# A change to a kernel

A Trainium2 kernel in Tile. Each change is traced through the code before it is run; then its result is given, and at the end why.

## The inputs

The reference program's inputs, by name, type and shape:

~~~text
L0_attn_src: float32 [4, 1024, 128]
L0_attn_ln1_g: float32 [128]
L0_attn_ln1_b: float32 [128]
L0_attn_ln2_g: float32 [128]
L0_attn_ln2_b: float32 [128]
L0_attn_W1: float32 [128, 512]
L0_attn_b1: float32 [512]
L0_attn_W2: float32 [512, 128]
L0_attn_b2: float32 [128]
L0_ffn_gate_w: float32 [8, 128]
L0_ffn_w1: float32 [8, 512, 128]
L0_ffn_b1: float32 [8, 512]
L0_ffn_w2: float32 [8, 128, 512]
L0_ffn_b2: float32 [8, 128]
L0_ffn_sw1: float32 [512, 128]
L0_ffn_sb1: float32 [512]
L0_ffn_sw2: float32 [128, 512]
L0_ffn_sb2: float32 [128]
L0_c: float32 [4, 128]
L0_wmod: float32 [128, 768]
~~~

## The kernel

This version passes the check below. Parts that the changes do not touch are left out, as marked.

~~~python
from contextlib import ExitStack
import concourse.bass as bass
import concourse.tile as tile
from concourse import mybir
from concourse._compat import with_exitstack
# ... lines 6 to 11 stand in the diff
P = 128
D = 128
B, S = 4, 1024
H, DH = 16, 8
W = 32
QT_N = 64
F = 512
# ... lines 19 to 24 stand in the diff
EPS = 1e-5
MASKED = -1e9
@with_exitstack
def adaln_layer(
    ctx: ExitStack,
    tc: tile.TileContext,
    x,
    ln1_g,
    ln1_b,
    ln2_g,
    ln2_b,
    ffw1,
    ffb1,
# ... lines 38 to 46 stand in the diff
    out,
):
    nc = tc.nc
    cp = ctx.enter_context(tc.tile_pool(name="const", bufs=1))
    def const(name, shape, dtype=F32):
        return cp.tile(shape, dtype, tag=name, name=name)
    one = ctx.enter_context(tc.tile_pool(name="one", bufs=1))
    two = ctx.enter_context(tc.tile_pool(name="two", bufs=2))
    small = ctx.enter_context(tc.tile_pool(name="small", bufs=3))
    xr = const("xr", [P, NT, D])
    x_v = x.rearrange("b (t p) d -> b p t d", p=P)
    out_v = out.rearrange("b (t p) d -> b p t d", p=P)
    def load_x(b, half):
        t0 = b * TPB + half * BT
        nc.sync.dma_start(xr[:, t0 : t0 + BT, :], x_v[b][:, half * BT : (half + 1) * BT, :])
    ct = const("ct", [P, B])
    nc.sync.dma_start(ct, c_t)
    load_x(0, 0)
    wm = two.tile([P, 6 * D], F32, tag="ex", name="wm", bufs=3)
    nc.sync.dma_start(wm, wmod)
    load_x(0, 1)
    col = lambda v: v.rearrange("(d one) -> d one", one=1)
    g1t = const("g1t", [P, 1])
    nc.sync.dma_start(g1t, col(ln1_g))
    b1t = const("b1t", [P, 1])
    nc.sync.dma_start(b1t, col(ln1_b))
    gb2 = const("gb2", [B, 2, D])
    nc.sync.dma_start(gb2[:, 0, :], ln2_g.partition_broadcast(B))
    nc.sync.dma_start(gb2[:, 1, :], ln2_b.partition_broadcast(B))
    g1 = const("g1", [P, D])
    nc.sync.dma_start(g1, ln1_g.partition_broadcast(P))
    b1f = const("b1f", [P, D])
    nc.sync.dma_start(b1f, ln1_b.partition_broadcast(P))
    fb2 = const("fb2", [P, D])
    nc.sync.dma_start(fb2, ffb2.partition_broadcast(P))
    f1 = const("f1", [P, F])
    nc.sync.dma_start(f1, ffw1)
    f2 = const("f2", [P, NF, D])
    nc.sync.dma_start(f2, ffw2.rearrange("(c p) d -> p c d", p=P))
    fb1 = const("fb1", [P, NF])
    nc.sync.dma_start(fb1, ffb1)
    gate = const("gate", [P, E])
    nc.sync.dma_start(gate, gate_t)
# ... lines 90 to 104 stand in the diff
        [P, 512], F32, tag="shared", name="shared_bank"
    )
# ... lines 107 to 113 stand in the diff
        return pss.tile(shape or [P, 512], F32, tag="bank", name=name)
    def bcast(v, n=BT):
        return v.unsqueeze(1).to_broadcast([P, n, D])
    sc = const("sc", [P, B])
    nc.scalar.activation(sc, ct, AF.Silu)
    ident = const("ident", [P, P])
    make_identity(nc, ident)
    nhalf = const("nhalf", [P, BT])
    nc.gpsimd.memset(nhalf, -0.5)
    identb = const("identb", [P, P], BF16)
    nc.vector.tensor_copy(identb, ident)
    blk = const("blk", [P, 4])
    nc.vector.tensor_reduce(
        blk, ident.rearrange("p (g j d) -> p j g d", j=4, d=DH), AX.XY, ALU.max
    )
    RQ = QT_N + 3 * H
    seed = const("seed", [RQ, 3, P], BF16)
    shifts = [const(f"shift{v}", [RQ, H, P], BF16) for v in range(3)]
    starts_of = (0, -W, -2 * W)
    def make_seed():
        nc.gpsimd.memset(seed, 0.0)
        for part in range(3):
            nc.gpsimd.affine_select(
                out=seed[QT_N:RQ, 0, 0:H], in_=seed[QT_N:RQ, 0, 0:H], pattern=[[-1, H]],
                compare_op=ALU.not_equal, fill=1.0, base=-H * part, channel_multiplier=1,
            )
        for v, d in enumerate(starts_of):
            rows = seed[0:QT_N, v, :]
            for sign in (1, -1):
                nc.gpsimd.affine_select(
                    out=rows, in_=rows, pattern=[[sign, P]], compare_op=ALU.is_ge,
                    fill=MASKED, base=W + sign * d, channel_multiplier=-sign,
                )
    def spread_seed(v, copy):
        rows = seed[0:QT_N, v, :].unsqueeze(1).to_broadcast([QT_N, H, P])
        heads_rows = seed[QT_N:RQ, 0, 0:H].unsqueeze(2).to_broadcast([3 * H, H, P])
        copy(shifts[v][0:QT_N, :, :], rows)
        copy(shifts[v][QT_N:RQ, :, :], heads_rows)
    masks = [const(f"maskl{v}", [P, 2, QT_N], BF16) for v in range(3)]
    def make_mask(v):
        ml = masks[v]
        nc.gpsimd.memset(ml, 0.0)
        for qi, d in enumerate(((0, -W), (-W, -W), (-W, -2 * W))[v]):
            for sign in (1, -1):
                nc.gpsimd.affine_select(
                    out=ml[:, qi, :], in_=ml[:, qi, :], pattern=[[-sign, QT_N]],
                    compare_op=ALU.is_ge, fill=MASKED, base=W + sign * d, channel_multiplier=sign,
                )
    v9s = [const(f"v9{i}", [P, TPB, H, DH + 1]) for i in range(2)]
    we = const("we", [P, NT, E + 1])
# ... lines 164 to 169 stand in the diff
    spread_seed(0, nc.scalar.copy)
    stats = {}
    def measure(src, tag):
        st = small.tile([P, BT, 6], F32, tag="st", name=f"st_{tag}")
        mv = small.tile([P, BT, 2], F32, tag="mv", name=f"mv_{tag}")
        rs = small.tile([P, BT], F32, tag="rs", name=f"rs_{tag}")
        for t in range(BT):
            nc.vector.bn_stats(st[:, t, :], src[:, t, :])
        for t in range(BT):
            nc.vector.bn_aggr(mv[:, t, :], st[:, t, :])
        nc.gpsimd.tensor_scalar(rs, mv[:, :, 1], EPS, None, ALU.add)
        nc.gpsimd.tensor_tensor(rs, rs, nhalf, ALU.pow)
        stats[tag] = mv, rs
    def apply(dst, src, tag):
        mv, rs = stats.pop(tag)
        for t in range(BT):
# ... lines 186 to 193 stand in the diff
    modt = const("modt", [P, 4, B])
    mod = const("mod", [P, B, 5, D])
    early = one.tile([P, NF * BT * P], F32, tag="hf", name="early")[0:B, :]
    raw = early[:, 0 : 6 * D].rearrange("b (a d) -> b a d", d=D)
    rows = early[:, 6 * D : 11 * D].rearrange("b (a d) -> b a d", d=D)
    pick = early[:, 11 * D : 15 * D].rearrange("b (a d) -> b a d", d=D)
    signs = one.tile([P, BT * P], F32, tag="x1t", name="signs")[0:B, :]
    signs = signs.rearrange("b (s a d) -> b s a d", s=2, d=D)
    def modulation_columns():
        pm = bank("pmt")
        for k, a in enumerate((0, 1, 3, 4)):
            nc.tensor.matmul(
                pm[:, k * B : (k + 1) * B], lhsT=wm[:, a * D : (a + 1) * D], rhs=sc,
                start=True, stop=True,
            )
        pm = pm[:, 0 : 4 * B].rearrange("p (k b) -> p k b", b=B)
        nc.vector.tensor_copy(modt, pm)
        for k in (1, 3):
            nc.vector.tensor_scalar(modt[:, k, :], modt[:, k, :], 1.0, None, ALU.add)
    def modulation_rows():
        for half in range(2):
            pm = bank(f"pmr{half}")[0:B, 0 : 3 * D]
            nc.tensor.matmul(
                pm, lhsT=sc, rhs=wm[:, half * 3 * D : (half + 1) * 3 * D], start=True, stop=True
            )
            nc.scalar.copy(raw[:, 3 * half : 3 * half + 3, :].rearrange("b a d -> b (a d)"), pm)
# ... lines 220 to 222 left out
        nc.vector.tensor_scalar(neg, g, 0.0, None, ALU.is_lt)
        nc.vector.scalar_tensor_tensor(pos, g, 0.25, pos, ALU.max, ALU.mult)
        nc.vector.scalar_tensor_tensor(neg, g, -0.25, neg, ALU.min, ALU.mult)
        nc.vector.tensor_tensor(pos, pos, neg, ALU.add)
        nc.vector.tensor_scalar(rows[:, 0, :], raw[:, 1, :], 1.0, None, ALU.add)
        nc.vector.tensor_copy(rows[:, 1, :], raw[:, 0, :])
        for k in range(2):
            nc.vector.tensor_tensor(rows[:, 2 + k, :], pos[:, 0, :], gb2[:, k, :], ALU.mult)
        nc.vector.tensor_copy(rows[:, 4, :], pos[:, 1, :])
        nc.vector.tensor_copy(pick, ident[0:B, 0:B].unsqueeze(2).to_broadcast([B, B, P]))
    def modulation_spread(b):
        for k0, n in ((0, 3), (3, 2)):
            pm = bank(f"pms{b}_{k0}")[:, 0 : n * D]
            nc.tensor.matmul(
                pm, lhsT=pick[:, b, :], rhs=rows[:, k0 : k0 + n, :].rearrange("b a d -> b (a d)"),
                start=True, stop=True,
            )
            nc.scalar.copy(mod[:, b, k0 : k0 + n, :].rearrange("p a d -> p (a d)"), pm)
    heads = {}
    normed = {}
    def half_of(b, half):
        t0 = b * TPB + half * BT
        return xr[:, t0 : t0 + BT, :]
    def measure_x(b, half):
        measure(half_of(b, half), f"a{b}_{half}")
    def apply_x(b, half):
        if (b, half) == (0, 1):
            n4 = two.tile([P, BT, D], F32, tag="y", name="n4_0_1")
        else:
            n4 = one.tile([P, BT, D], F32, tag="n4", name=f"n4_{b}_{half}")
        apply(n4, half_of(b, half), f"a{b}_{half}")
        normed[b, half] = n4
    def keys(b, half):
        if half == 0:
            heads[b] = (
                two.tile([P, S], F32, tag="kt", name=f"kt{b}"),
                two.tile([P, 4, S], F32, tag="ks", name=f"ks{b}"),
                two.tile([P, 2 * TPB - 2, H, DH + 1], F32, tag="win", name=f"win{b}"),
            )
        kt, ks, _ = heads[b]
        cols = slice(half * BT * P, (half + 1) * BT * P)
        turned(
            kt[:, cols], normed[b, half], modt[:, 1, b : b + 1], modt[:, 0, b : b + 1],
            f"pk{b}_{half}",
        )
    def spread_keys(b, half, j):
        kt, ks, _ = heads[b]
        cols = slice(half * BT * P, (half + 1) * BT * P)
        if j < 2:
            nc.vector.tensor_scalar(ks[:, j, cols], kt[:, cols], blk[:, j : j + 1], None, ALU.mult)
        else:
            nc.scalar.activation(ks[:, j, cols], kt[:, cols], AF.Copy, scale=blk[:, j : j + 1])
    def make_v(b, half):
        n4 = normed.pop((b, half))
        v9 = v9s[b % 2]
        split = lambda v: v.rearrange("p t (h d) -> p t h d", d=DH)
        nc.gpsimd.tensor_tensor(n4, n4, bcast(mod[:, b, 0, :]), ALU.mult)
        nc.gpsimd.tensor_tensor(
            v9[:, half * BT : (half + 1) * BT, :, 0:DH], split(n4), split(bcast(mod[:, b, 1, :])),
            ALU.add,
        )
        if half:
            wins = heads[b][2].rearrange("p (t i) h d -> p i t (h d)", i=2)
            vf = v9.rearrange("p t h d -> p t (h d)")
            n = TPB - 1
            nc.sync.dma_start(wins[0 : P - W, 0, :, :], vf[W:P, 0:n, :])
            nc.sync.dma_start(wins[P - W : P, 0, :, :], vf[0:W, 1:TPB, :])
            nc.sync.dma_start(wins[0:W, 1, :, :], vf[P - W : P, 0:n, :])
            nc.sync.dma_start(wins[W:P, 1, :, :], vf[0 : P - W, 1:TPB, :])
    def window(t, qi):
        return min(max(t * P + qi * QT_N - W, 0), S - P)
    def variant(t):
        return 0 if t == 0 else 2 if t == TPB - 1 else 1
    nms, nqs, exps, pos = {}, {}, {}, {}
    def scores(i):
        b, t = divmod(i, TPB)
        kt, ks, _ = heads[b]
        nm = small.tile([P, H], F32, tag="nm", name=f"nm{i}")
        ps = [psb.tile([P, 2, 4, P], F32, tag="big", name=f"s_{i}_{gp}") for gp in range(2)]
        for g in range(4):
            nc.tensor.matmul(
                ps[g // 2][:, g % 2, :, :],
                lhsT=masks[variant(t)].rearrange("p a q -> p (a q)"),
                rhs=identb.unsqueeze(1).to_broadcast([P, 4, P]),
                start=True, stop=False, skip_group_check=True,
            )
        for qi in range(2):
            q0, k0 = t * P + qi * QT_N, window(t, qi)
            for g in range(4):
                rows = slice(32 * g, 32 * (g + 1))
                nc.tensor.matmul(
                    ps[g // 2][qi * QT_N : (qi + 1) * QT_N, g % 2, :, :],
                    lhsT=kt[rows, q0 : q0 + QT_N], rhs=ks[rows, :, k0 : k0 + P],
                    start=False, stop=True, skip_group_check=True,
                )
        for gp in range(2):
            nc.vector.tensor_reduce(
                nm[:, 8 * gp : 8 * gp + 8].rearrange("p (g j) -> p g j", g=2),
                ps[gp], AX.X, ALU.max, negate=True,
            )
        parts = npads[i % 2][:, QT_N:RQ].rearrange("p (s h) -> p s h", s=3)
        rest = small.tile([P, H], F32, tag="rest", name=f"rest{i}")
# ... lines 325 to 328 left out
    def maxima(i):
        pq = shared_bank[0:RQ, 320 + 64 * (i % 2) : 384 + 64 * (i % 2)].bitcast(BF16)
        nc.tensor.transpose(pq, npads[i % 2], identb)
        nqs[i] = two.tile([RQ, P], BF16, tag="nq", name=f"nq{i}")
        nc.scalar.copy(nqs[i], pq)
    def exponentials(i):
        b, t = divmod(i, TPB)
        kt, ks, _ = heads[b]
        nq = nqs.pop(i)
        ps = [psb.tile([P, 2, 4, 2, QT_N], F32, tag="big", name=f"st_{i}_{gp}") for gp in range(2)]
        for h in range(H):
            g, j = divmod(h, 4)
# ... lines 341 to 354 left out
        for qi in range(2):
            q0, k0 = t * P + qi * QT_N, window(t, qi)
            for g in range(4):
                rows = slice(32 * g, 32 * (g + 1))
                nc.tensor.matmul(
                    ps[g // 2][:, g % 2, :, qi, :],
                    lhsT=kt[rows, k0 : k0 + P], rhs=ks[rows, :, q0 : q0 + QT_N],
# ... lines 362 to 364 left out
    def evaluate(i, gp):
        ex = two.tile([P, 2, 4, 2, QT_N], F32, tag="ex", name=f"ex_{i}_{gp}", bufs=3)
        nc.scalar.activation(ex, exps[i][gp], AF.Exp)
        exps[i, gp] = ex
    blocks = {}
    def values(i, quarter):
        b, t = divmod(i, TPB)
        _, _, win = heads[b]
        v9 = v9s[b % 2]
        if quarter == 0:
            pos[i] = shared_bank[:, 160 * (i % 2) : 160 * (i % 2) + H * (DH + 1)].rearrange(
# ... lines 376 to 378 left out
        gp, g2 = divmod(quarter, 2)
        for j in range(4):
            h = 4 * quarter + j
            for qi in range(2):
                w = 2 * t + qi
                edge = w == 0 or w == 2 * TPB - 1
                v = v9[:, t, h, :] if edge else win[:, w - 1, h, :]
# ... lines 386 to 388 left out
                    start=True, stop=True, skip_group_check=True,
                )
        if quarter < 3:
            return
        if i % BT == 0:
            blocks[i // BT] = two.tile([P, BT, D], F32, tag="y", name=f"y{i // BT}")
        y = blocks[i // BT][:, i % BT, :].rearrange("p (h d) -> p h d", d=DH)
        rd = small.tile([P, H], F32, tag="rd", name=f"rd{i}")
        nc.vector.reciprocal(rd, o[:, :, DH])
        nc.vector.tensor_tensor(y, o[:, :, 0:DH], rd.unsqueeze(2).to_broadcast([P, H, DH]), ALU.mult)
        nc.gpsimd.tensor_tensor(y, y, v9[:, t, :, 0:DH], ALU.add)
    kept = {}
    def x_of(m):
        return xr[:, m * BT : (m + 1) * BT, :]
    def mod_of(m, k):
        return mod[:, m * BT // TPB, k, :]
    def measure_y(m):
        measure(blocks[m], f"b{m}")
    def apply_y(m):
# ... lines 408 to 417 stand in the diff
        hf = one.tile([P, NF, BT * P], F32, tag="hf", name=f"hf_{m}")
        kept[m] = x1, x1t, hf
    def widen(m, c):
        x1, x1t, hf = kept[m]
# ... lines 422 to 427 stand in the diff
        for t in range(BT):
            for c in range(NF):
                nc.tensor.matmul(
                    pg[:, t, :], lhsT=hf[:, c, t * P : (t + 1) * P], rhs=f2[:, c, :],
                    start=c == 0, stop=c == NF - 1,
                )
        kept[m] = x1, pg
    def add_ff(m):
        x1, pg = kept[m]
        nc.vector.tensor_tensor(x1, x1, pg, ALU.add)
    def measure_ff(m):
        measure(kept[m][0], f"c{m}")
    def apply_ff(m):
        x1, _ = kept[m]
        apply(x1, x1, f"c{m}")
        nc.gpsimd.tensor_tensor(x1, x1, bcast(mod_of(m, 2)), ALU.mult)
    def add_x(m):
        nc.vector.tensor_tensor(x_of(m), x_of(m), kept[m][0], ALU.add)
# ... lines 446 to 461 stand in the diff
        routing[m] = lg
    def start_route(m):
        lg = routing[m]
        mx = small.tile([P, BT], F32, tag="mx", name=f"mx{m}")
        nc.vector.tensor_reduce(mx, lg, AX.X, ALU.max, negate=True)
        pr = small.tile([P, BT, E], F32, tag="pr", name=f"pr{m}")
        nc.vector.tensor_tensor(pr, lg, mx.unsqueeze(2).to_broadcast([P, BT, E]), ALU.add)
        routing[m] = pr
# ... lines 470 to 476 stand in the diff
        nc.vector.tensor_tensor(pr, pr, sm.unsqueeze(2).to_broadcast([P, BT, E]), ALU.mult)
        four = [P, BT, E, E]
        other, own = pr.unsqueeze(2).to_broadcast(four), pr.unsqueeze(3).to_broadcast(four)
        gt = small.tile(four, BF16, tag="gt", name=f"gt{m}", bufs=1)
        eq = small.tile(four, BF16, tag="eq", name=f"eq{m}", bufs=1)
        nc.vector.tensor_tensor(gt, other, own, ALU.is_gt)
        nc.vector.tensor_tensor(eq, other, own, ALU.is_equal)
        nc.vector.tensor_tensor(eq, eq, tri.unsqueeze(1).to_broadcast(four), ALU.mult)
        nc.vector.tensor_tensor(gt, gt, eq, ALU.add)
        rk = small.tile([P, BT, E], F32, tag="rk", name=f"rk{m}")
        nc.vector.tensor_reduce(rk, gt, AX.X, ALU.add)
# ... lines 488 to 558 stand in the diff
    at(0, "b", modulation_rows)
    at(0, "A", apply_x, 0, 1)
    at(0, "d", modulation_spread, 0)
    at(0, "B", make_v, 0, 0)
    at(1, "b", keys, 0, 1)
    for j in range(4):
        at(1, "B", spread_keys, 0, 1, j)
    at(1, "B", make_v, 0, 1)
    for b in range(1, B):
        at(b + 1, "a", modulation_spread, b)
    for b in range(1, B):
        i = (b - 1) * TPB
        for half in range(2):
            at(i + 1 + 4 * half, "A", measure_x, b, half)
            at(i + 1 + 4 * half, "B", apply_x, b, half)
            at(i + 2 + 4 * half, "a", keys, b, half)
            for j in range(4):
                at(i + 2 + 4 * half, "B", spread_keys, b, half, j)
            at(i + 3 + 4 * half, "B", make_v, b, half)
    for m in range(NBLK):
        q = m * BT
        at(q + 7, "B", measure_y, m)
        at(q + 8, "A", apply_y, m)
        at(q + 8, "b", turn, m)
        at(q + 8, "d", widen, m, 0)
        at(q + 9, "b", widen, m, 1)
# ... lines 585 to 603 stand in the diff
    measure_x(0, 1)
    for i in range(2):
        for q in range(2):
            own = slice(q * QT_N, (q + 1) * QT_N)
            nc.vector.tensor_copy(npads[i][own, 0:QT_N], identb[own, own])
    make_mask(1)
    for v9 in v9s:
        nc.gpsimd.memset(v9[:, :, :, DH : DH + 1], 1.0)
    nc.gpsimd.memset(we[:, :, E : E + 1], 1.0)
    make_mask(2)
    nc.gpsimd.tensor_tensor(b1f, b1f, fb2, ALU.add)
    nc.gpsimd.memset(tri, 1.0)
    nc.gpsimd.affine_select(
        out=tri, in_=tri, pattern=[[1, E], [-1, E]], compare_op=ALU.is_gt,
# ... lines 618 to 631 stand in the diff
            scores(i)
        if 0 <= i - 1 < NT:
            maxima(i - 1)
        go("b")
        if now:
            values(i - 3, 0)
        go("a")
        if now:
            values(i - 3, 1)
        if before:
            exponentials(i - 2)
            evaluate(i - 2, 0)
        go("d")
        if before:
            evaluate(i - 2, 1)
        go("B")
        if now:
            values(i - 3, 2)
# ... lines 650 to 657 stand in the diff
    from concourse.bass_utils import run_bass_kernel_spmd
# ... lines 659 to 665 stand in the diff
        "ln1_b": attn("ln1_b"),
        "ln2_g": attn("ln2_g"),
        "ln2_b": attn("ln2_b"),
        "ffw1": attn("W1"),
        "ffb1": attn("b1").reshape(NF, P).T,
# ... lines 671 to 679 stand in the diff
    }
    nc = bacc.Bacc("TRN2", target_bir_lowering=False, num_devices=1)
    arrays, args = {}, []
    for name, v in given.items():
        v = np.ascontiguousarray(v)
        arrays[f"in_{name}"] = v
        args.append(
            nc.dram_tensor(f"in_{name}", v.shape, mybir.dt.from_np(v.dtype), kind="ExternalInput").ap()
        )
    args.append(nc.dram_tensor("out_0", (B, S, D), F32, kind="ExternalOutput").ap())
    with tile.TileContext(nc) as tc:
        adaln_layer(tc, *args)
    r = run_bass_kernel_spmd(nc, [arrays], core_ids=[0])
    return r.results[0]["out_0"]
~~~

## The check

Each version is built for the chip and then run in the instruction-level simulator with its race detector on. The run must end, and the outputs must be finite and agree with the reference within bounds. A version can fail by a data race, a semaphore race, a deadlock, NaN or inf, wrong values, a read of memory that it has not written, or a refusal by the build. The simulator fills memory that was never written with NaN and refuses most reads of bytes that still belong to an earlier tile. Tile gives a tile its slot at its first write; tiles of one tag take their slots in the order in which the code first writes them, while other ready work may be reordered; a deadlock over slots is found when the kernel is built. The race detector takes semaphore waits and drains, with what follows from them, as order. Queue order serves between TensorE's matmuls and transposes, except in the row-tile case below; on another engine it does not order a compute instruction's write after an earlier compute instruction's read, whatever the distance. It also counts as data races, when nothing orders them, two engines on one PSUM bank and 32-partition quadrant, reads included; two matmuls from different row tiles of one tiling mode into one bank and quadrant; and two Pool instructions in which different Q7 cores both read or both write the same 16 partitions, the cores being counted from each operand's start partition. A wait on an engine's compute instruction covers its earlier compute instructions. Most reads of SBUF or PSUM bytes last written under another tensor's name are refused, padding included.

## Change 1, to the kernel above

~~~diff
--- before.py
+++ after.py
@@ -6,6 +6,7 @@
 from concourse.masks import make_identity
 F32 = mybir.dt.float32
 BF16 = mybir.dt.bfloat16
+I32 = mybir.dt.int32
 AF = mybir.ActivationFunctionType
 ALU = mybir.AluOpType
 AX = mybir.AxisListType
@@ -19,6 +20,11 @@
 NF = F // P
 E = 8
 BT = 4
+GR = 256
+NG = 2 * 4096 // GR + E
+LIST = 4096 + GR
+ROWS = E * LIST + E * GR
+WROW = F + NF * D + NF
 TPB = S // P
 NT = B * TPB
 NBLK = NT // BT
@@ -38,9 +44,7 @@
     ffw2,
     ffb2,
     gate_t,
-    w1_t,
-    b1_t,
-    w2_t,
+    wcat,
     b2,
     c_t,
     wmod,
@@ -90,15 +94,10 @@
     for b in range(1, B):
         load_x(b, 0)
         load_x(b, 1)
-    b1e = const("b1e", [P, E + 1, NF])
-    nc.sync.dma_start(b1e, b1_t)
     b2e = const("b2e", [E + 1, D])
     nc.sync.dma_start(b2e, b2)
-    w1e = const("w1e", [P, E + 1, F])
-    w2e = const("w2e", [P, E + 1, NF, D])
-    for e in (E, *range(E)):
-        nc.sync.dma_start(w1e[:, e, :], w1_t[e])
-        nc.sync.dma_start(w2e[:, e, :, :], w2_t[e].rearrange("(c p) d -> p c d", p=P))
+    ws = const("ws", [P, WROW])
+    nc.sync.dma_start(ws, wcat[E * P : (E + 1) * P, :])
     psb = ctx.enter_context(tc.tile_pool(name="psb", bufs=3, space=bass.MemoryType.PSUM))
     pss = ctx.enter_context(tc.tile_pool(name="pss", bufs=1, space=bass.MemoryType.PSUM))
     shared_bank = ctx.enter_context(tc.tile_pool(name="psq", bufs=1, space=bass.MemoryType.PSUM)).tile(
@@ -107,7 +106,7 @@
     engines = mybir.EngineType
     ctx.enter_context(
         tc.manual_schedule(
-            engines={engines.PE, engines.DVE, engines.Activation, engines.Pool}
+            engines={engines.PE, engines.DVE, engines.Activation, engines.Pool, engines.SP}
         )
     )
     def bank(name, shape=None):
@@ -164,6 +163,39 @@
     tri = const("tri", [P, E, E])
     npads = [const(f"npad{i}", [P, RQ], BF16) for i in range(2)]
     h2t = const("h2t", [P, NT * P])
+    lists = tc.dram_tile([ROWS, D + 2], F32, name="lists")
+    results = tc.dram_tile([2 * NT * P + 8 * P, D], F32, name="results")
+    tri_p = const("tri_p", [P, P], BF16)
+    ones_p = const("ones_p", [P, P], BF16)
+    list_of = const("list_of", [P, E])
+    place_of = const("place_of", [P, NT])
+    SETS = 8
+    blank = two.tile([P, SETS, D + 2], F32, tag="wg", name="blank", bufs=3)
+    def make_lists():
+        nc.gpsimd.memset(blank, 0.0)
+        nc.gpsimd.iota(
+            blank[:, :, D + 1], pattern=[[1, SETS]], base=2 * NT * P, channel_multiplier=SETS,
+            allow_small_or_imprecise_dtypes=True,
+        )
+        nc.gpsimd.memset(ones_p, 1.0)
+        nc.gpsimd.affine_select(
+            out=tri_p, in_=ones_p, pattern=[[1, P]], compare_op=ALU.is_gt,
+            fill=0.0, base=0, channel_multiplier=-1,
+        )
+        nc.gpsimd.iota(
+            list_of, pattern=[[LIST, E]], base=0, channel_multiplier=0,
+            allow_small_or_imprecise_dtypes=True,
+        )
+        nc.gpsimd.iota(
+            place_of, pattern=[[2 * BT * P, NBLK], [P, BT]], base=0, channel_multiplier=1,
+            allow_small_or_imprecise_dtypes=True,
+        )
+    def clear_lists(k):
+        n = P * SETS
+        nc.sync.dma_start(
+            lists[k * n : (k + 1) * n, :].rearrange("(p n) c -> p (n c)", n=SETS),
+            blank.rearrange("p n c -> p (n c)"),
+        )
     make_seed()
     make_mask(0)
     spread_seed(1, nc.vector.tensor_copy)
@@ -186,8 +218,10 @@
             nc.vector.tensor_scalar(
                 dst[:, t, :], src[:, t, :], mv[:, t, 0:1], rs[:, t : t + 1], ALU.subtract, ALU.mult
             )
-    def turned(dst, src, scale, shift, name):
-        pt = bank(name)
+    def wide_bank(name):
+        return psb.tile([P, 2, 512], F32, tag="big", name=name)[:, 0, :]
+    def turned(dst, src, scale, shift, name, space=bank):
+        pt = space(name)
         for t in range(BT):
             nc.tensor.transpose(pt[:, t * P : (t + 1) * P], src[:, t, :], ident)
         nc.scalar.activation(dst, pt, AF.Identity, bias=shift, scale=scale)
@@ -408,10 +442,10 @@
         x1 = two.tile([P, BT, D], F32, tag="x1", name=f"x1_{m}")
         apply(x1, blocks.pop(m), f"b{m}")
         kept[m] = (x1,)
-    def turn(m):
+    def turn(m, space=bank):
         (x1,) = kept[m]
         x1t = one.tile([P, BT * P], F32, tag="x1t", name=f"x1t_{m}")
-        turned(x1t, x1, g1t, b1t, f"px1_{m}")
+        turned(x1t, x1, g1t, b1t, f"px1_{m}", space)
         nc.gpsimd.tensor_tensor(x1, x1, bcast(g1), ALU.mult)
         nc.gpsimd.tensor_tensor(x1, x1, bcast(b1f), ALU.add)
         nc.gpsimd.tensor_tensor(x_of(m), x_of(m), bcast(mod_of(m, 3)), ALU.add)
@@ -422,6 +456,15 @@
         pf = bank(f"pf{m}_{c}")
         nc.tensor.matmul(pf, lhsT=f1[:, c * P : (c + 1) * P], rhs=x1t, start=True, stop=True)
         nc.scalar.activation(hf[:, c, :], pf, AF.Relu, bias=fb1[:, c : c + 1])
+    def widen_pair(m, c0):
+        _, x1t, hf = kept[m]
+        pf = psb.tile([P, 2, BT * P], F32, tag="big", name=f"pf{m}_{c0}")
+        for c in range(2):
+            w = f1[:, (c0 + c) * P : (c0 + c + 1) * P]
+            nc.tensor.matmul(pf[:, c, :], lhsT=w, rhs=x1t, start=True, stop=True)
+        for c in range(2):
+            bias = fb1[:, c0 + c : c0 + c + 1]
+            nc.scalar.activation(hf[:, c0 + c, :], pf[:, c, :], AF.Relu, bias=bias)
     def narrow(m):
         x1, _, hf = kept[m]
         pg = bank(f"pg{m}", [P, BT, D])
@@ -446,16 +489,18 @@
         measure(x_of(m), f"d{m}")
     def apply_x2(m):
         apply(kept[m][0], x_of(m), f"d{m}")
-    def turn_again(m):
+    def turn_again(m, space=bank):
         x1, _ = kept.pop(m)
         b = m * BT // TPB
         turned(
             h2t[:, m * BT * P : (m + 1) * BT * P], x1, modt[:, 3, b : b + 1], modt[:, 2, b : b + 1],
-            f"ph{m}",
+            f"ph{m}", space,
         )
     routing = {}
-    def score_experts(m):
-        lg = bank(f"pl{m}")[:, 0 : BT * E].rearrange("p (t e) -> p t e", e=E)
+    def corner(name):
+        return shared_bank
+    def score_experts(m, space=bank):
+        lg = space(f"pl{m}")[:, 0 : BT * E].rearrange("p (t e) -> p t e", e=E)
         for t in range(BT):
             cols = slice((m * BT + t) * P, (m * BT + t + 1) * P)
             nc.tensor.matmul(lg[:, t, :], lhsT=h2t[:, cols], rhs=gate, start=True, stop=True)
@@ -470,7 +515,7 @@
     def route_exp(m):
         nc.scalar.activation(routing[m], routing[m], AF.Exp)
     def route(m):
-        pr = routing.pop(m)
+        pr = routing[m]
         sm = small.tile([P, BT], F32, tag="sm", name=f"sm{m}")
         nc.vector.tensor_reduce(sm, pr, AX.X, ALU.add)
         nc.vector.reciprocal(sm, sm)
@@ -488,71 +533,258 @@
         nc.vector.scalar_tensor_tensor(
             we[:, m * BT : (m + 1) * BT, 0:E], rk, 2.0, pr, ALU.is_lt, ALU.mult
         )
-    accs = {}
-    pair = []
-    def up(m, e):
-        if len(pair) % 2 == 0:
-            pair.append(two.tile([P, 2, NF, BT * P], F32, tag="ks", name=f"hg{m}_{e}"))
-            hg = pair[-1][:, 0, :, :]
+        mine = small.tile([P, BT, E], BF16, tag="mine", name=f"mine{m}", bufs=2)
+        nc.vector.tensor_scalar(mine, rk, 2.0, None, ALU.is_lt)
+        upto = small.tile([P, BT + 1, E], BF16, tag="upto", name=f"upto{m}", bufs=2)
+        if m == 0:
+            nc.vector.memset(upto[:, 0, :], 0.0)
         else:
-            hg = pair.pop()[:, 1, :, :]
+            nc.vector.tensor_copy(upto[:, 0, :], counted[m - 1][:, BT, :])
+        for t in range(BT):
+            nc.vector.tensor_tensor(upto[:, t + 1, :], upto[:, t, :], mine[:, t, :], ALU.add)
+        counted[m] = upto
+        routing[m] = rk, pr, mine
+    counted, listed = {}, {}
+    def turn_back(m, space=bank):
+        pt = space(f"pb{m}")
+        for t in range(BT):
+            cols = slice((m * BT + t) * P, (m * BT + t + 1) * P)
+            nc.tensor.transpose(pt[:, t * P : (t + 1) * P], h2t[:, cols], ident)
+        pt = pt.rearrange("p (t d) -> p t d", d=D)
+        rows2 = [
+            two.tile([P, BT, D + 2], F32, tag=f"row{k}", name=f"row{m}_{k}") for k in range(2)
+        ]
+        for k in range(2):
+            nc.scalar.copy(rows2[k][:, :, 0:D], pt)
+        listed[m] = rows2
+    def count(m, space=bank):
+        _, _, mine = routing[m]
+        pc = space(f"pc{m}")[:, 0 : BT * E]
+        flat = lambda v: v.rearrange("p t e -> p (t e)")
+        nc.tensor.matmul(pc, lhsT=tri_p, rhs=flat(mine), start=True, stop=False)
+        nc.tensor.matmul(pc, lhsT=ones_p, rhs=flat(counted[m][:, 0:BT, :]), start=False, stop=True)
+        routing[m] = (*routing[m], pc.rearrange("p (t e) -> p t e", e=E))
+    def locate(m):
+        rk, pr, _, pc = routing[m]
+        at_row = small.tile([P, BT, E], F32, tag="at_row", name=f"at_row{m}")
+        nc.vector.tensor_tensor(
+            at_row, pc, list_of.unsqueeze(1).to_broadcast([P, BT, E]), ALU.add
+        )
+        routing[m] = rk, pr, at_row
+    def address(m):
+        rk, pr, at_row = routing.pop(m)
+        rowf = small.tile([P, 2, BT], F32, tag="rowf", name=f"rowf{m}")
+        for k in range(2):
+            row = listed[m][k]
+            for v, dst in ((at_row, rowf[:, k, :]), (pr, row[:, :, D])):
+                own = small.tile([P, BT, E], F32, tag="own", name=f"own{m}_{k}")
+                nc.vector.scalar_tensor_tensor(own, rk, float(k), v, ALU.is_equal, ALU.mult)
+                nc.vector.tensor_reduce(dst, own, AX.X, ALU.add)
+            nc.vector.tensor_scalar(
+                row[:, :, D + 1], place_of[:, m * BT : (m + 1) * BT], float(k * BT * P), None,
+                ALU.add,
+            )
+        listed[m] = listed[m], rowf
+    sent = []
+    def alone(inst, group, why):
+        tc.declare_no_dep(inst, group=group, reason=why)
+        tc.add_to_no_dep_group(group, inst)
+    def send(m, t):
+        rows2, rowf = listed[m]
+        for k in range(2):
+            rowi = small.tile([P, 1], I32, tag="rowi", name=f"rowi{m}_{t}_{k}")
+            nc.gpsimd.tensor_copy(rowi, rowf[:, k, t : t + 1])
+            go_out = nc.gpsimd.indirect_dma_start(
+                out=lists, out_offset=bass.IndirectOffsetOnAxis(ap=rowi, axis=0),
+                in_=rows2[k][:, t, :], in_offset=None,
+            )
+            alone(go_out.ins, "lists", "every row of the lists is written by one token")
+            sent.append(go_out.ins)
+    def make_map():
+        pn = bank("pn")[:, 0:E]
+        nc.tensor.matmul(pn, lhsT=ones_p, rhs=counted[NBLK - 1][:, BT, :], start=True, stop=True)
+        big = two.tile([P, 2016], F32, tag="win", name="map")
+        step = big[:, 0:16]
+        nc.gpsimd.iota(
+            step, pattern=[[GR, 16]], base=0, channel_multiplier=0,
+            allow_small_or_imprecise_dtypes=True,
+        )
+        number = big[:, 16 : 16 + NG]
+        nc.gpsimd.iota(
+            number, pattern=[[1, NG]], base=0, channel_multiplier=0,
+            allow_small_or_imprecise_dtypes=True,
+        )
+        more = big[:, 64 : 64 + 16 * E].rearrange("p (e i) -> p e i", i=16)
+        n = big[:, 192 : 192 + E]
+        nc.vector.tensor_copy(n, pn)
+        nc.vector.tensor_tensor(
+            more, n.unsqueeze(2).to_broadcast([P, E, 16]),
+            step.unsqueeze(1).to_broadcast([P, E, 16]), ALU.is_gt,
+        )
+        groups = big[:, 200 : 200 + E]
+        nc.vector.tensor_reduce(groups, more, AX.X, ALU.add)
+        first = big[:, 208 : 208 + E + 1]
+        nc.vector.memset(first[:, 0:1], 0.0)
+        for e in range(E):
+            nc.vector.tensor_tensor(
+                first[:, e + 1 : e + 2], first[:, e : e + 1], groups[:, e : e + 1], ALU.add
+            )
+        done = big[:, 224 : 224 + NG * E].rearrange("p (g e) -> p g e", e=E)
+        nc.vector.tensor_tensor(
+            done, first[:, 1 : E + 1].unsqueeze(1).to_broadcast([P, NG, E]),
+            number.unsqueeze(2).to_broadcast([P, NG, E]), ALU.is_le,
+        )
+        whose = big[:, 544 : 544 + NG]
+        nc.vector.tensor_reduce(whose, done, AX.X, ALU.add)
+        origin = big[:, 584 : 584 + E + 1]
+        nc.vector.tensor_scalar(origin, first, float(-GR), None, ALU.mult)
+        nc.vector.tensor_tensor(origin[:, 0:E], origin[:, 0:E], list_of, ALU.add)
+        nc.vector.tensor_scalar(
+            origin[:, E : E + 1], origin[:, E : E + 1], float(E * LIST), None, ALU.add
+        )
+        names = big[:, 596 : 596 + E + 1]
+        nc.gpsimd.iota(
+            names, pattern=[[1, E + 1]], base=0, channel_multiplier=0,
+            allow_small_or_imprecise_dtypes=True,
+        )
+        own = big[:, 608 : 608 + NG * (E + 1)].rearrange("p (g e) -> p g e", e=E + 1)
+        nc.vector.tensor_tensor(
+            own, whose.unsqueeze(2).to_broadcast([P, NG, E + 1]),
+            names.unsqueeze(1).to_broadcast([P, NG, E + 1]), ALU.is_equal,
+        )
+        nc.vector.tensor_tensor(
+            own, own, origin.unsqueeze(1).to_broadcast([P, NG, E + 1]), ALU.mult
+        )
+        begin = big[:, 968 : 968 + 2 * NG].rearrange("p (k g) -> p k g", k=2)
+        nc.vector.tensor_reduce(begin[:, 0, :], own, AX.X, ALU.add)
+        nc.vector.scalar_tensor_tensor(
+            begin[:, 0, :], number, float(GR), begin[:, 0, :], ALU.mult, ALU.add
+        )
+        nc.vector.tensor_scalar(
+            begin[:, 1, :], whose, float(E - 1), float(P), ALU.min, ALU.mult
+        )
+        nc.vector.tensor_copy(begins, begin)
+    begins = const("begins", [P, 2, NG], I32)
+    fetched = {}
+    def fetch(g):
+        row = nc.sync.value_load(begins[0:1, 0, g : g + 1], min_val=0, max_val=ROWS - GR)
+        whose = nc.sync.value_load(begins[0:1, 1, g : g + 1], min_val=0, max_val=(E - 1) * P)
+        xg = two.tile([P, GR // P, D + 2], F32, tag="xg", name=f"xg{g}", bufs=3)
+        get = nc.sync.dma_start(
+            xg, lists[bass.ds(row, GR), :].rearrange("(j p) c -> p j c", p=P)
+        )
+        if g == 0:
+            for inst in sent:
+                tc.add_manual_dep(
+                    get.ins, inst.name,
+                    mybir.DependencyInfo(mybir.DependencyClass.Sync, mybir.DependencyReason.DATA),
+                    reason="all rows of the lists are there",
+                )
+        wg = two.tile([P, WROW], F32, tag="wg", name=f"wg{g}", bufs=3)
+        nc.sync.dma_start(wg, wcat[bass.ds(whose, P), :])
+        fetched[g] = xg, wg
+    turned_rows, hidden = {}, {}
+    def turn_rows(g):
+        xg, _ = fetched[g]
+        pt = shared_bank[:, 0:GR]
+        for j in range(GR // P):
+            nc.tensor.transpose(pt[:, j * P : (j + 1) * P], xg[:, j, 0:D], ident)
+        xt = two.tile([P, GR], F32, tag="xt", name=f"xt{g}")
+        nc.scalar.copy(xt, pt)
+        turned_rows[g] = xt
+    def group_up(g):
+        _, wg = fetched[g]
+        xt = turned_rows.pop(g)
+        hg = two.tile([P, NF, GR], F32, tag="ks", name=f"hg{g}")
+        ph = psb.tile([P, NF, GR], F32, tag="big", name=f"ph{g}")
+        for c in range(NF):
+            nc.tensor.matmul(
+                ph[:, c, :], lhsT=wg[:, c * P : (c + 1) * P], rhs=xt, start=True, stop=True
+            )
+        for c in range(NF):
+            b = F + NF * D + c
+            nc.scalar.activation(hg[:, c, :], ph[:, c, :], AF.Gelu, bias=wg[:, b : b + 1])
+        hidden[g] = hg
+    arrived = []
+    def group_down(g):
+        xg, wg = fetched.pop(g)
+        hg = hidden.pop(g)
+        py = bank(f"pyg{g}", [P, GR // P, D])
+        for j in range(GR // P):
+            for c in range(NF):
+                nc.tensor.matmul(
+                    py[:, j, :], lhsT=hg[:, c, j * P : (j + 1) * P],
+                    rhs=wg[:, F + c * D : F + (c + 1) * D], start=c == 0, stop=c == NF - 1,
+                )
+        yg = two.tile([P, GR // P, D], F32, tag="yg", name=f"yg{g}", bufs=3)
+        for j in range(GR // P):
+            nc.vector.tensor_scalar(yg[:, j, :], py[:, j, :], xg[:, j, D : D + 1], None, ALU.mult)
+        for j in range(GR // P):
+            to = small.tile([P, 1], I32, tag="to", name=f"to{g}_{j}")
+            nc.gpsimd.tensor_copy(to, xg[:, j, D + 1 : D + 2])
+            go_out = nc.gpsimd.indirect_dma_start(
+                out=results, out_offset=bass.IndirectOffsetOnAxis(ap=to, axis=0),
+                in_=yg[:, j, :], in_offset=None,
+            )
+            alone(go_out.ins, "results", "a result has a place of its own, or one nobody reads")
+            arrived.append(go_out.ins)
+    def combine(m):
+        b, half = divmod(m, TPB // BT)
+        xs = x_of(m)
+        yk = two.tile([P, 2, BT, D], F32, tag="ex", name=f"yk{m}", bufs=3)
+        n = 2 * BT * P
+        get = nc.sync.dma_start(
+            yk.rearrange("p k t d -> p (k t) d"),
+            results[m * n : (m + 1) * n, :].rearrange("(s p) d -> p s d", p=P),
+        )
+        if m == 0:
+            for inst in arrived:
+                tc.add_manual_dep(
+                    get.ins, inst.name,
+                    mybir.DependencyInfo(mybir.DependencyClass.Sync, mybir.DependencyReason.DATA),
+                    reason="all results are there",
+                )
+        nc.vector.tensor_tensor(yk[:, 0, :, :], yk[:, 0, :, :], yk[:, 1, :, :], ALU.add)
+        nc.gpsimd.tensor_tensor(yk[:, 0, :, :], yk[:, 0, :, :], bcast(mod[:, b, 4, :]), ALU.mult)
+        nc.vector.tensor_tensor(xs, xs, yk[:, 0, :, :], ALU.add)
+        nc.sync.dma_start(out_v[b][:, half * BT : (half + 1) * BT, :], xs)
+    def up(m):
+        hg = two.tile([P, NF, BT * P], F32, tag="ks", name=f"hs{m}")
         for c0 in range(0, NF, 2):
-            ph = psb.tile([P, 2, BT * P], F32, tag="big", name=f"ph{m}_{e}_{c0}")
+            ph = psb.tile([P, 2, BT * P], F32, tag="big", name=f"phs{m}_{c0}")
             for c in range(c0, c0 + 2):
                 nc.tensor.matmul(
-                    ph[:, c - c0, :], lhsT=w1e[:, e, c * P : (c + 1) * P],
+                    ph[:, c - c0, :], lhsT=ws[:, c * P : (c + 1) * P],
                     rhs=h2t[:, m * BT * P : (m + 1) * BT * P], start=True, stop=True,
                 )
             for c in range(c0, c0 + 2):
+                b = F + NF * D + c
                 nc.scalar.activation(
-                    hg[:, c, :], ph[:, c - c0, :], AF.Gelu, bias=b1e[:, e, c : c + 1]
-                )
-        return hg
-    def down(m, e, hg):
-        shared = e == E
-        if shared:
-            pw = bank(f"pw{m}", [E + 1, BT * P])
-            for t in range(BT):
-                nc.tensor.transpose(pw[:, t * P : (t + 1) * P], we[:, m * BT + t, :], ident)
-            wt = two.tile([E + 1, BT * P], F32, tag="kt", name=f"wt{m}")
-            nc.vector.tensor_copy(wt, pw)
-            accs[m] = two.tile([P, BT, D], F32, tag="y", name=f"acc{m}")
-        acc = accs[m]
-        py = bank(f"py{m}_{e}", [P, BT, D])
+                    hg[:, c, :], ph[:, c - c0, :], AF.Gelu, bias=ws[:, b : b + 1]
+                )
+        hidden[m, "shared"] = hg
+    weights = {}
+    def weigh(m):
+        pw = shared_bank[0 : E + 1, :]
+        for t in range(BT):
+            nc.tensor.transpose(pw[:, t * P : (t + 1) * P], we[:, m * BT + t, :], ident)
+        weights[m] = two.tile([E + 1, BT * P], F32, tag="kt", name=f"wt{m}")
+        nc.vector.tensor_copy(weights[m], pw)
+    def down(m):
+        hg = hidden.pop((m, "shared"))
+        wt = weights.pop(m)
+        py = bank(f"py{m}", [P, BT, D])
         for t in range(BT):
             cols = slice(t * P, (t + 1) * P)
             for c in range(NF):
                 nc.tensor.matmul(
-                    py[:, t, :], lhsT=hg[:, c, cols], rhs=w2e[:, e, c, :],
-                    start=c == 0, stop=c == NF - 1 and not shared,
-                )
-            if shared:
-                nc.tensor.matmul(py[:, t, :], lhsT=wt[:, cols], rhs=b2e, start=False, stop=True)
-        if shared:
-            nc.vector.tensor_copy(acc, py)
-            return
-        for t in range(BT):
-            nc.vector.scalar_tensor_tensor(
-                acc[:, t, :], py[:, t, :], we[:, m * BT + t, e : e + 1], acc[:, t, :],
-                ALU.mult, ALU.add,
-            )
-        if e == E - 1:
-            b, half = divmod(m, TPB // BT)
-            xs = xr[:, m * BT : (m + 1) * BT, :]
-            nc.vector.tensor_tensor(acc, acc, bcast(mod[:, b, 4, :]), ALU.mult)
-            nc.gpsimd.tensor_tensor(xs, xs, acc, ALU.add)
-            nc.sync.dma_start(out_v[b][:, half * BT : (half + 1) * BT, :], xs)
-    def experts():
-        before = None
-        for m in range(NBLK):
-            for e in (E, *range(E)):
-                hg = up(m, e)
-                yield
-                if before is not None:
-                    down(*before)
-                    yield
-                before = m, e, hg
-        down(*before)
+                    py[:, t, :], lhsT=hg[:, c, cols], rhs=ws[:, F + c * D : F + (c + 1) * D],
+                    start=c == 0, stop=False,
+                )
+            nc.tensor.matmul(py[:, t, :], lhsT=wt[:, cols], rhs=b2e, start=False, stop=True)
+        acc = two.tile([P, BT, D], F32, tag="y", name=f"acc{m}")
+        nc.vector.tensor_tensor(acc, py, bcast(mod_of(m, 4)), ALU.mult)
+        nc.gpsimd.tensor_tensor(x_of(m), x_of(m), acc, ALU.add)
     places = {}
     def at(i, place, f, *args):
         places.setdefault((i, place), []).append(lambda: f(*args))
@@ -585,19 +817,27 @@
         at(q + 9, "d", widen, m, 2)
         at(q + 10, "b", widen, m, 3)
         at(q + 10, "d", narrow, m)
-        at(*((q + 11, "A") if q + 10 < NT + 3 else (q + 10, "d")), add_ff, m)
+        at(q + 11, "A", add_ff, m)
         at(q + 11, "B", measure_ff, m)
         at(q + 12, "B", apply_ff, m)
         at(q + 13, "B", add_x, m)
         at(q + 14, "A", apply_x2, m)
         at(q + 15, "b", turn_again, m)
         at(q + 15, "d", score_experts, m)
-        at(*((q + 16, "A") if q + 15 < NT + 3 else (q + 15, "d")), start_route, m)
+        at(q + 16, "A", start_route, m)
         at(q + 16, "B", route_exp, m)
         at(q + 17, "B", route, m)
+        at(q + 20, "c", turn_back, m)
+        at(q + 21, "c", count, m)
+        at(q + 22, "A", locate, m)
+        at(q + 22, "B", address, m)
+        for t in range(BT):
+            at(q + 22 + t // 2, "C", send, m, t)
+    for k in range(ROWS // (P * SETS)):
+        at(4 + k // 3, "C", clear_lists, k)
     measure_x(0, 0)
+    apply_x(0, 0)
     modulation_columns()
-    apply_x(0, 0)
     keys(0, 0)
     for j in range(4):
         spread_keys(0, 0, j)
@@ -618,14 +858,11 @@
         fill=0.0, base=0, channel_multiplier=0,
     )
     at(1, "B", spread_seed, 2, nc.scalar.copy)
-    work = experts()
-    last = max(i for i, _ in places)
-    for i in range(last + 1):
+    make_lists()
+    for i in range(NT + 3):
         def go(place):
-            for f in places.get((i, place), ()):
+            for f in places.pop((i, place), ()):
                 f()
-            if i > NT + 2 and place in "abcd":
-                next(work)
         now, before = 0 <= i - 3 < NT, 0 <= i - 2 < NT
         go("A")
         if i < NT:
@@ -650,8 +887,103 @@
         go("c")
         if now:
             values(i - 3, 3)
-    for _ in work:
-        pass
+        go("C")
+    def send_all(m, ts=range(BT)):
+        for t in ts:
+            send(m, t)
+    add_ff(6)
+    measure_ff(6)
+    measure_y(7)
+    turn_again(5, wide_bank)
+    send_all(3, (2, 3))
+    up(0)
+    turn_back(4, wide_bank)
+    count(4, corner)
+    locate(4)
+    address(4)
+    send_all(4)
+    apply_y(7)
+    score_experts(5, corner)
+    start_route(5)
+    route_exp(5)
+    up(1)
+    apply_ff(6)
+    turn(7, wide_bank)
+    weigh(0)
+    route(5)
+    down(0)
+    add_x(6)
+    widen_pair(7, 0)
+    up(2)
+    turn_back(5, wide_bank)
+    count(5, corner)
+    widen_pair(7, 2)
+    locate(5)
+    address(5)
+    weigh(1)
+    down(1)
+    send_all(5)
+    up(3)
+    apply_x2(6)
+    narrow(7)
+    add_ff(7)
+    measure_ff(7)
+    turn_again(6, wide_bank)
+    weigh(2)
+    down(2)
+    apply_ff(7)
+    score_experts(6, corner)
+    start_route(6)
+    route_exp(6)
+    up(4)
+    add_x(7)
+    route(6)
+    weigh(3)
+    down(3)
+    apply_x2(7)
+    turn_back(6, wide_bank)
+    up(5)
+    turn_again(7, wide_bank)
+    count(6, corner)
+    locate(6)
+    address(6)
+    weigh(4)
+    down(4)
+    send_all(6)
+    score_experts(7, corner)
+    start_route(7)
+    route_exp(7)
+    route(7)
+    up(6)
+    turn_back(7, wide_bank)
+    count(7, corner)
+    locate(7)
+    address(7)
+    send_all(7)
+    weigh(5)
+    make_map()
+    down(5)
+    up(7)
+    fetch(0)
+    fetch(1)
+    weigh(6)
+    down(6)
+    fetch(2)
+    weigh(7)
+    down(7)
+    turn_rows(0)
+    turn_rows(1)
+    group_up(0)
+    for g in range(NG):
+        if g + 2 < NG:
+            turn_rows(g + 2)
+        if g + 1 < NG:
+            group_up(g + 1)
+        group_down(g)
+        if g + 3 < NG:
+            fetch(g + 3)
+    for m in range(NBLK):
+        combine(m)
 def kernel(**inputs):
     import concourse.bacc as bacc
     import numpy as np
@@ -659,7 +991,10 @@
     a = {k: np.asarray(v) for k, v in inputs.items()}
     attn = lambda k: a["L0_attn_" + k]
     ffn = lambda k: a["L0_ffn_" + k]
-    rows = lambda v: v.reshape(-1, NF, P).transpose(2, 0, 1)
+    w1 = np.concatenate([ffn("w1"), ffn("sw1")[None]]).transpose(0, 2, 1)
+    w2 = np.concatenate([ffn("w2"), ffn("sw2")[None]]).transpose(0, 2, 1)
+    b1 = np.concatenate([ffn("b1"), ffn("sb1")[None]])
+    split = lambda v: v.reshape(E + 1, NF, P, -1).transpose(0, 2, 1, 3).reshape((E + 1) * P, -1)
     given = {
         "x": attn("src"),
         "ln1_g": attn("ln1_g"),
@@ -671,9 +1006,7 @@
         "ffw2": attn("W2"),
         "ffb2": attn("b2"),
         "gate_t": ffn("gate_w").T,
-        "w1_t": np.concatenate([ffn("w1"), ffn("sw1")[None]]).transpose(0, 2, 1),
-        "b1_t": rows(np.concatenate([ffn("b1"), ffn("sb1")[None]])),
-        "w2_t": np.concatenate([ffn("w2"), ffn("sw2")[None]]).transpose(0, 2, 1),
+        "wcat": np.concatenate([w1.reshape((E + 1) * P, F), split(w2), split(b1)], axis=1),
         "b2": np.concatenate([ffn("b2"), ffn("sb2")[None]]),
         "c_t": a["L0_c"].T,
         "wmod": a["L0_wmod"],
~~~

### Trace

1. Hunks in order.
   - Constants: GR=256, NG=40, LIST=4352, ROWS=36864, WROW=1028.
   - Arguments: `wcat` replaces three expert inputs. Resident `w1e`, `w2e`, `b1e` go and `ws` arrives.
   - SP joins the manual schedule.
   - DRAM tiles `lists` and `results`; `blank` (tag `wg`), `make_lists`, `clear_lists`.
   - `wide_bank` (tag `big`), `corner` (`shared_bank`), `space` arguments, `widen_pair`.
   - `route` now keeps `rk`, `pr`, `mine`; `upto` (bufs 2) carries counts.
   - `turn_back`, `count`, `locate`, `address`, `send`: rows scattered to `lists`.
   - `make_map`, `fetch`, `turn_rows`, `group_up`, `group_down`, `combine`.
   - `up`, `weigh`, `down` for the shared expert only.
   - Schedule: places c and C, loop cut at NT+3=35, hand-written tail; host packing.

2. SBUF. Removed: 9·2048·2+144 = 37008 B per partition. Added: `ws` 4112, `wg` 3·4160=12480, `xg` 3120, `yg` 3072, rows 8320, `xt` 2048, together 33152. Small tiles add about 2.3 KiB. The total falls. `map` is 2016 floats, exactly the `win` shape 14·16·9.

3. PSUM. `big` is 4 KiB × 3 = 6 banks, plus `bank` and `shared_bank` = 8. `ph` [P,4,256] is 4 KiB, and each matmul stays in one bank. Two single-matmul groups share a bank with `start=True`. The Trainium skill's PSUM page says this clears bits, not data, so the earlier finished half survives. `py[:, j, :]` closes before the next j starts.

4. Can the single `bank` slot deadlock now that orders are fixed? `narrow` is at (q+10,d) and its reader `add_ff` at (q+11,A). A c-place user between them needs q'+20 or q'+21 = q+10, impossible since q is a multiple of 4. `score_experts` (q+15,d) to `start_route` (q+16,A): the offsets differ by 5 and 6, again impossible. `count` (q+21,c) to `locate` (q+22,A): nothing in C takes a bank. In the tail, `narrow(7)` is followed at once by `add_ff(7)`; `pg6` is read by `add_ff(6)` first. It closes.

5. Is any stage lost when the loop ends at i=34? m=3: `turn_back` 32, `count` 33, `locate` and `address` 34, sends t=0,1 at 34; the rest by `send_all(3, (2, 3))`. m=4: `route` at 33, later stages explicit. m=5: `apply_x2` at 34, then `turn_again(5, wide_bank)` onward. m=6: `narrow` at 34, then `add_ff(6)`. m=7: its values end at 34, then `measure_y(7)` onward. The statistic `d{m}` is measured inside `add_x`, since the line follows it directly. All eight blocks complete once.

6. Slot lifetimes. `ks`: `up(0)`, `up(1)` fill both, and `up(2)` follows `down(0)`; the pattern holds to `up(7)` after `down(5)`. `group_up(g+1)` precedes `group_down(g)` and follows `group_down(g-1)`. `row0`/`row1`: `turn_back(5)` reuses m=3, already sent; `turn_back(7)` follows `send_all(5)`. `mine` and `upto`: `route(7)` reuses m=5, counted earlier. `y`: `acc1` needs `blocks[7]`, dropped by `apply_y(7)` before `down(0)`. `x1_7` needs `x1_5`, finished by `turn_again(5)`. `rk` and `pr` hold at most two or three blocks.

7. SP order. `fetch(0..2)` fill the three `xg` slots; `blank` was last read at step 15, so its `wg` slot is free. `fetch(g+3)` comes after `group_down(g)`, whose work is already queued on PE, DVE and Pool. `turn_rows(g+2)` uses a fetch issued one iteration earlier. `xt` for g=2 waits only for `group_up(0)`, queued earlier on PE. No cycle.

8. Row addresses. `tri_p[k,p]`=1 for p>k, so `pc` counts earlier partitions of this tile, and `ones_p` times `upto[t]` adds every earlier tile. Counts per partition are at most 32, exact in BF16. Rows are therefore unique in a list, up to 4095 < 4352. `place_of` + k·512 gives m·1024 + k·512 + t·128 + p; `combine` reads "(s p)" with s = k·4+t. They agree.

9. Map. `more` sums to ceil(n/256), with 16 steps reaching 4096. The total lies between 32 and 39, under NG=40. Group g of expert e starts at e·4352 + (g−first[e])·256. Unused groups start at 34816+256u, u at most 7, ending at 36864 = ROWS; the bound 36608 is met. Columns: `done` 224..544, `whose` 544..584, `own` 608..968, `begin` 968..1048, no overlap. Values stay below 2^24. `whose` is capped at 7 before multiplying by P, so the `wcat` slice is legal.

10. Who writes what is read? 36 clears × 1024 rows cover all of `lists`; they run at steps 4 to 15, before sends at 22. The clears are not members of group "lists", so their ordering with sends remains. Column D and D+1 are written by `address` before `send`. `combine` reads rows 0..8191, each written by rank 0 or 1 of one token; the dead rows 8192..9215 are unread. No unwritten read.

11. DRAM order. `get` of `fetch(0)` has a Sync dependency on every entry of `sent`, and later fetches follow it on SP, whose sequencer did the wait. The Trainium skill's DMA page says the semaphore wait, not the queue, supplies that order. `combine(0)` does the same with `arrived`. Closed for reads.

12. Are scatters to dead rows racing? A blank row's target is 8192 + (row mod 1024), distinct inside one 128-row DMA. `to` has 3 slots, so scatter n waits for n−3; only n−1 and n−2 overlap. Same halves of neighbouring groups collide only if both contain blanks in the same quarter of 1024. Expert e's last group lies in quarter (e+G−1) mod 4. With about four or five groups per expert the next tail is several groups later. For the last expert, G=4 gives quarter 2 and unused quarter 2 is three groups on; G=5 gives quarter 3, four on. Only G=2 or 6 for expert 7 puts quarter 0 beside unused quarter 0; a short expert can do likewise. Correction to treating all repeats as races: typical counts are ordered by the slot. A residue remains, dependent on data.

13. Engine legality. Pool operands are all SBUF: `rowf`, `xg`, `blank`, `yk`, `x_of`. DVE instructions take one PSUM input: `locate` (`pc`), `down` (`py`), `group_down` (`py`). Indirect scatters issue from Pool, as the Trainium skill's DMA page requires. `wcat` columns match: w1 0..511, w2 512..1023, bias from 1024. Expert b2 still enters through `wt` and `b2e`.

14. Weighing. No certain fault was met. The riskiest new access is the unordered scatter into `results`; `tag="to"` with three slots and distinct `place_of` rows close it for ordinary routing. What remains is a skewed routing, and how the race detector counts scatters declared free of dependencies, which would be a data race. The forecast is a pass.

Verdict before the run: it passes the check (chance of passing: 70 in 100).

### Result

The version passed the check.

## Why change 1 passed

A near version deadlocked:

~~~text
DeadlockException: Deadlock detected!
Tile pc0_2488 (needed by I-2489, InstMatmult from kernel.py::564) is waiting for a slot of tag 'bank' of pool 'pss' (bufs=1); all of that tag's slots are held by pg2_2457.
If the tiles on a line above must be live at the same time, raise bufs= for their tag or give some of them another tag.
  line 1019, in kernel: with tile.TileContext(nc) as tc:
~~~

From that version to this one:

~~~diff
--- before.py
+++ after.py
@@ -188,5 +188,5 @@
         )
         nc.gpsimd.iota(
-            place_of, pattern=[[P, NT]], base=0, channel_multiplier=1,
+            place_of, pattern=[[2 * BT * P, NBLK], [P, BT]], base=0, channel_multiplier=1,
             allow_small_or_imprecise_dtypes=True,
         )
@@ -582,5 +582,5 @@
                 nc.vector.tensor_reduce(dst, own, AX.X, ALU.add)
             nc.vector.tensor_scalar(
-                row[:, :, D + 1], place_of[:, m * BT : (m + 1) * BT], float(k * NT * P), None,
+                row[:, :, D + 1], place_of[:, m * BT : (m + 1) * BT], float(k * BT * P), None,
                 ALU.add,
             )
@@ -733,7 +733,8 @@
         xs = x_of(m)
         yk = two.tile([P, 2, BT, D], F32, tag="ex", name=f"yk{m}", bufs=3)
+        n = 2 * BT * P
         get = nc.sync.dma_start(
-            yk.rearrange("p k t d -> p k t d"),
-            results[0 : 2 * NT * P, :].rearrange("(k m t p) d -> m p k t d", k=2, t=BT, p=P)[m],
+            yk.rearrange("p k t d -> p (k t) d"),
+            results[m * n : (m + 1) * n, :].rearrange("(s p) d -> p s d", p=P),
         )
         if m == 0:
@@ -826,11 +827,11 @@
         at(q + 16, "A", start_route, m)
         at(q + 16, "B", route_exp, m)
-        at(q + 16, "c", turn_back, m)
         at(q + 17, "B", route, m)
-        at(q + 18, "c", count, m)
-        at(q + 19, "A", locate, m)
-        at(q + 19, "B", address, m)
+        at(q + 20, "c", turn_back, m)
+        at(q + 21, "c", count, m)
+        at(q + 22, "A", locate, m)
+        at(q + 22, "B", address, m)
         for t in range(BT):
-            at(q + 19 + t // 2, "C", send, m, t)
+            at(q + 22 + t // 2, "C", send, m, t)
     for k in range(ROWS // (P * SETS)):
         at(4 + k // 3, "C", clear_lists, k)
@@ -895,7 +896,10 @@
     measure_y(7)
     turn_again(5, wide_bank)
+    send_all(3, (2, 3))
+    up(0)
+    turn_back(4, wide_bank)
+    count(4, corner)
     locate(4)
     address(4)
-    up(0)
     send_all(4)
     apply_y(7)
~~~

The easiest place to break is the one-slot `bank` tag. `narrow(m)` fills `pg{m}` at `(q + 10, "d")` and only `add_ff(m)` at `(q + 11, "A")` frees it. Within a step the loop runs d before c.

In the near version `count(0)` ran at 18 "c", while `narrow(2)`, with q = 8, had run at 18 "d". `pc0` therefore needed the slot that `pg2` held, the pair the message names. `add_ff(2)` stands at 19 "A". `locate(0)` stands there too and was registered earlier, because the m loop reaches 0 before 2. Under `tc.manual_schedule` VectorE thus has `locate(0)`, which needs `pc0`, ahead of `add_ff(2)`, which frees `pg2`. That closes the cycle; the position of `locate(0)` in it is read from the code, not printed by the message.

`at(q + 21, "c", count, m)` and `at(q + 22, "A", locate, m)` keep it right. Since q is a multiple of 4, count falls on steps 1 mod 4, narrow on 2 and `score_experts` on 3. `turn_back`, on 0 mod 4 in both versions, also meets no open bank. Between count's c and the next A only `values(i - 3, 3)`, which uses `shared_bank`, and place C run, and `send` and `clear_lists` take no bank.

The rule is Tile's: a slot is given at first write, in code order.

On a chip. No chip run of this version is shown, and a pass in the simulator leaves that open.

The trace in hindsight. Step 4 decided it: it tested the single `bank` slot against fixed orders and found the offsets incompatible modulo 4, which is what separates the passing version from the near one. One detail of step 12 is false: "Only G=2 or 6" leaves out G=10 and G=14, which also put the last group of expert 7 in quarter 0, since G can reach 16. The counts hold: 37008 bytes removed, 33152 listed as added, 36 clears of 1024 rows making 36864, and 32 to 39 groups. The result settles step 14's doubt about scatters declared free of dependencies for this run's routing. Whether this run's routing repeated dead rows as step 12 describes is not shown.

To carry over. When stages are rescheduled around a one-slot PSUM tag under fixed engine orders, list every interval from first write to last reader, and check that no other user of the tag starts inside it.
